# A change to a kernel

A Trainium2 kernel in raw Bass. Each change is traced through the code before it is run; then its result is given, and at the end why.

## The inputs

The reference program's inputs, by name, type and shape:

~~~text
L0_attn_x: float32 [4, 1024, 256]
L0_attn_w_qkv: float32 [6144, 256]
L0_attn_w_out: float32 [256, 2048]
L0_ffn_up_kernel: float32 [256, 1024]
L0_ffn_up_bias: float32 [1024]
L0_ffn_down_kernel: float32 [1024, 256]
L0_ffn_down_bias: float32 [256]
~~~

## The kernel

This version passes the check below. Parts that the changes do not touch are left out, as marked.

~~~python
import math
from contextlib import ExitStack
import numpy as np
import concourse.bass as bass
from concourse import mybir
F32 = mybir.dt.float32
F32R = mybir.dt.float32r
U32 = mybir.dt.uint32
ACT = mybir.ActivationFunctionType
ALU = mybir.AluOpType
AXX = mybir.AxisListType.X
BATCH, SEQ, DIM = 4, 1024, 256
HEADS, HEAD = 16, 128
FF = 1024
P = 128
TOK = BATCH * SEQ
TILES = TOK // P
BT = SEQ // P
CT = DIM // P
FT = FF // P
BLOCK = 32
SCALE = 1.0 / math.sqrt(HEAD)
EPS = 1e-5
HALF = SEQ // 2
PAIRS = BATCH * HEADS // 2
PAIRS_PER_SEQ = HEADS // 2
CHUNK = 2 * P
QUARTERS = SEQ // CHUNK
SEQ_CHUNKS = HEADS * QUARTERS
PAIR_GROUPS = 12
QUAD = 32
QUADS = P // QUAD
CHUNK_MOVES = 2 * QUADS
WCOLS = 6 * HEAD
MX_COLS = 2 * DIM * FF // P
ROUNDS = PAIRS // 2
SEQ_ROUNDS = PAIRS_PER_SEQ // 2
MX_STEP = MX_COLS // ROUNDS
LN_STEP = TILES // ROUNDS
MX_HALF = MX_COLS // 2
SPLIT = 2
def layer(nc, d):
    with ExitStack() as ctx:
        def sb(name, shape, dt=F32):
            return ctx.enter_context(nc.sbuf_tensor(name, shape, dt))
        def sem(name):
            return ctx.enter_context(nc.semaphore(name))
        def pb(name, shape):
            return ctx.enter_context(nc.psum_tensor(name, shape, F32))
        w_split = nc.dram_tensor("w_qkv_parts", [PAIRS_PER_SEQ, P, 2, CT, WCOLS], F32, kind="Internal").ap()
        wo_split = nc.dram_tensor("w_out_parts", [PAIRS_PER_SEQ, P, 2, 2, DIM], F32, kind="Internal").ap()
        ident = sb("ident", [P, P])
        cos = sb("cos", [P, SEQ])
# ... lines 54 to 65 left out
        p_hi = seq_parts[:, 3, 0].rearrange("p c s -> p (c s)")[:, 0:2 * SPLIT * CHUNK].rearrange(
            "p (s a j q) -> p s a j q", s=2, a=2 * QUADS, j=SPLIT)
        v_lo = seq_parts[:, 3, 1].rearrange("p c s -> p (c s)")[:, 0:4 * SPLIT * HEAD].rearrange(
            "p (b j d) -> p b j d", b=2, j=SPLIT)
        rope_a = sb("rope_a", [P, 2, HALF])
# ... lines 71 to 73 left out
        keys_first = sb("keys_first", [P, 2, 2 * QUADS, BT, QUAD], F32R)
# ... lines 75 to 107 left out
        slot_ps = pb("slot_ps", [P, 2, 512])
# ... lines 109 to 113 left out
        FIRST_BANKS = [w_ps[:, :], o_ps[:, :], s_ps[1][:, 0:512], s_ps[1][:, 512:1024], slot_ps[:, 0], slot_ps[:, 1],
# ... lines 115 to 118 left out
        PARTS = {"qk0": slice(0, 256), "qk1": slice(256, 512), "v": slice(512, 768)}
# ... lines 120 to 127 left out
        proj_ready = sem("proj_ready")
        rope_in = sem("rope_in")
        first_mult = sem("first_mult")
        first_sum = sem("first_sum")
        first_rotated_hi = sem("first_rotated_hi")
        rope_mult = sem("rope_mult")
        rope_sum = sem("rope_sum")
        rope_hi = sem("rope_hi")
        first_qk_dve = sem("first_qk_dve")
        qk_ready = sem("qk_ready")
        v_ready = sem("v_ready")
        v_lo_ready = sem("v_lo_ready")
        p_hi_ready = sem("p_hi_ready")
        p_lo_ready = sem("p_lo_ready")
        scores_ready = sem("scores_ready")
        max_ready = sem("max_ready")
        probs_ready = sem("probs_ready")
        blocks_turned = sem("blocks_turned")
        keys_moved = [sem(f"keys_moved{n}") for n in range(4)]
        o_ready = sem("o_ready")
# ... lines 148 to 189 left out
        GROUPS = {(2, 1): (0, "qk0", 0), (3, 1): (1, "qk0", 1), (4, 0): (2, "qk0", 2), (4, 1): (3, "v", 0),
                  (5, 0): (4, "qk0", 3), (6, 0): (5, "v", 1), (6, 1): (6, "qk1", 0), (7, 0): (7, "v", 2),
                  (7, 1): (8, "qk1", 1), (0, 0): (9, "qk1", 2), (0, 1): (10, "qk1", 3), (1, 0): (11, "v", 3)}
        FIRST_GROUPS = [(m, *g) for m, g in enumerate((("qk0", 0), ("qk0", 2), ("qk0", 1), ("qk0", 3), ("v", 0), ("v", 1),
                                                       ("qk1", 0), ("v", 2), ("qk1", 1)))]
        V_TILES = (1, 2, 0, 3)
        V_SPLIT = tuple(n for n in range(4) if V_TILES[n] < SPLIT // 2)
        USED = {"qk0": 5, "v": 12, "qk1": 11}
        LN_SLOT, MX_SLOT = (5, 1), (13, 1)
        MX_PARTS = {0: (2,), 2: (3,), 3: (4,), 6: (5,), 7: (6, 7), 8: (8, 9), 10: (10,), 11: (11,), 12: (12,), 15: (0, 1)}
        def group_at(k, slot, last):
            g = GROUPS.get((k % 8, slot))
            if g is None:
                return None
            ahead = k // 8 + (1 if k % 8 >= 2 else 0)
            if last and ahead > 1:
                return None
            return (*g, ahead)
        def qk_number(part, n):
            return n + (4 if part == "qk1" else 0)
        def qk_slot(part, n):
            return (0 if part == "qk0" else 1), 1 - n // 2, n % 2
        PEELED = 4
        def chunk_moves(i, k):
            return (i * 4 + k // 4 + 1) * (CHUNK_MOVES * 16)
        def steps(eng, step):
            for k in range(PEELED):
                step(0, k, True, False)
            with eng.Fori(0, ROUNDS - 1) as i:
                for k in range(PEELED, PEELED + 16):
                    if k < 16:
                        step(i, k, False, False)
                    else:
                        step(i + 1, k - 16, False, False)
            for k in range(PEELED, 18):
                step(ROUNDS - 1, k, False, True)
# ... lines 226 to 228 left out
            def rounds(i, splitting):
                for k in range(PEELED, PEELED + 16):
                    if k < 16:
                        step(i, k, False, False, splitting)
                    else:
                        step(i + 1, k - 16, False, False, splitting)
# ... lines 235 to 244 left out
        GROUPS_FF = TOK // HALF
        GT = HALF // P
        FIRST_HALVES = (slice(0, BT // 2), slice(BT // 2, BT))
        LN_COLS = slice(0, LN_STEP)
        def ln_tile(i):
            return (i * LN_STEP + BT) % TILES
        @block.sync
        def _(sp):
            def load_part(p, pw, part, first=False):
                if not first:
                    sp.wait_ge(w_ready[part], p * 16)
                sp.dma_start(w_raw[:, :, PARTS[part]], d["w_qkv"][pw][:, :, PARTS[part]]).then_inc(w_loaded[part], 16)
            def load_wo(p, pw, h, first=False):
                if not first:
                    sp.wait_ge(wo_ready[h], p * 16)
                sp.dma_start(wo_raw[:, h, :], d["w_out"][pw][:, h, :]).then_inc(wo_loaded[h], 16)
            def store_part(p, part):
                sp.wait_ge(w_ready[part], (p + 1) * 16)
                sp.dma_start(w_split[p][:, :, :, PARTS[part]],
                             w_parts[:, :, :, PARTS[part]].bitcast(F32)).then_inc(w_stored[part], 16)
            def store_wo(p, h):
                sp.wait_ge(wo_ready[h], (p + 1) * 16)
                sp.dma_start(wo_split[p][:, h], wo_parts[:, h].bitcast(F32)).then_inc(wo_stored[h], 16)
            def reload_part(p, part):
                sp.wait_ge(w_stored[part], PAIRS_PER_SEQ * 16)
                sp.wait_ge(proj_ready, (p - 1) * PAIR_GROUPS + USED[part])
                sp.dma_start(w_parts[:, :, :, PARTS[part]].bitcast(F32),
                             w_split[p % PAIRS_PER_SEQ][:, :, :, PARTS[part]]).then_inc(w_ready[part], 16)
            def reload_wo(p, h):
                sp.wait_ge(wo_stored[h], PAIRS_PER_SEQ * 16)
                sp.wait_ge(out_ready, p * 8 - (4 if h == 0 else 0))
                sp.dma_start(wo_parts[:, h].bitcast(F32), wo_split[p % PAIRS_PER_SEQ][:, h]).then_inc(wo_ready[h], 16)
            def load_x(b, half, part):
                cols, from_cols = slice(half * HALF, (half + 1) * HALF), bass.ds(b * SEQ + half * HALF, HALF)
                sp.dma_start(seq_parts[:, 0, part, :, cols].bitcast(F32), d["xnt"][part][:, :, from_cols]).then_inc(x_ready[half], 16)
            def load_y(b, c):
                sp.dma_start(y[:, 2 * c:2 * c + 2, :], d["x"][:, bass.ds(b * BT + 2 * c, 2), :]).then_inc(y_loaded[c], 16)
            def store_y(b, c):
                sp.wait_ge(y_added, b * SEQ_CHUNKS + (SEQ_CHUNKS - QUARTERS + 1 + c))
                sp.dma_start(d["y"][:, bass.ds(b * BT + 2 * c, 2), :], y[:, 2 * c:2 * c + 2, :]).then_inc(y_stored, 16)
            def load_ln(i):
                sp.dma_start(ln_x[:, :, :], d["x"][:, bass.ds(ln_tile(i), LN_STEP), :]).then_inc(ln_loaded, 16)
            def load_mx(i):
                sp.dma_start(mx_raw[:, :], d["mx_rows"][:, bass.ds(i * MX_STEP, MX_STEP)]).then_inc(mx_loaded, 16)
            def store_ln(i):
                sp.wait_ge(ln_lo_ready, i + 1)
                tok = bass.ds(ln_tile(i) * P, LN_STEP * P)
                sp.dma_start(d["xnt"][0][:, :, tok], ln_hi[:, :, :].bitcast(F32)).then_inc(ln_stored, 16)
                sp.dma_start(d["xnt"][1][:, :, tok], ln_lo[:, :, :].bitcast(F32)).then_inc(ln_stored, 16)
            def store_mx(i):
                sp.wait_ge(mx_copied, i + 1)
                sp.dma_start(d["mx"][:, bass.ds(i * MX_STEP, MX_STEP)], mx_turned[:, :]).then_inc(mx_stored, 16)
# ... lines 297 to 313 left out
            def move_tile(c, k, t):
                slot = k % 2
                sp.wait_ge(blocks_turned, c * 2 + t + 1)
                if t == 0 and c >= 2:
                    sp.wait_ge(o_ready, c - 1)
                for a in range(QUADS):
                    sp.dma_start(keys_first[:, slot, t * QUADS + a].rearrange("p j q -> p (j q)").bitcast(F32),
                                 turned_blocks[a * QUAD:(a + 1) * QUAD, slot, t].rearrange("p b j q -> p b (j q)")
                                 ).then_inc(keys_moved[k % 4], 16)
# ... lines 323 to 401 left out
            def load_seq(b):
                for part in range(2):
                    sp.dma_start(seq_parts[:, b % 3, part].bitcast(F32),
                                 d["xnt"][part][:, :, b * SEQ:(b + 1) * SEQ]).then_inc(seq_loaded[b], 16)
            def load_rows(g, n):
                sp.dma_start(y_in[:, n], d["y"][:, bass.ds(g * GT, GT), :]).then_inc(y_in_loaded[n], 16)
            def store_rows(g, n):
                sp.wait_ge(rows_ready, (g + 1) * 2)
                sp.dma_start(d["out"][:, bass.ds(g * GT, GT), :], y_out[:, n]).then_inc(out_stored[n], 16)
# ... lines 411 to 428 left out
        def rope_slot(p, m):
            if isinstance(p, int) and p == 0 and m in (2, 3):
                first_rows = turned_blocks[:, 1].rearrange("p t b j q -> p (t b j q)")[:, (m - 2) * SEQ:(m - 1) * SEQ]
                return first_rows[:, 0:HALF], first_rows[:, HALF:SEQ]
            return rope_a[:, m % 2, :], rope_b[:, m % 2, :]
        def by_remainder(a):
            return a.rearrange("p (j k b) -> p j b k", k=QUAD, b=QUADS)
        def as_remainders(a):
            return a.rearrange("p (j b k) -> p j b k", k=QUAD, b=QUADS)
        FIRST_ROTATED = 4
        FIRST_TAKEN = (0, 2, 1, 3)
        FIRST_PIECES = [(0, slice(0, HALF)), (2, slice(0, CHUNK)), (1, slice(0, HALF)), (2, slice(CHUNK, HALF)), (3, slice(0, HALF))]
        def first_piece(n):
            m, at = FIRST_PIECES[n]
            head, kind, half = qk_slot("qk0", m)
            cols = slice(half * HALF + at.start, half * HALF + at.stop)
            a, b = rope_slot(0, m)
            total, hi, lo = a[:, at], qk_hi[:, head, kind, cols], qk_lo[:, head, kind, cols]
            if kind == 1:
                total, hi, lo = by_remainder(total), as_remainders(hi), as_remainders(lo)
            return a[:, at], b[:, at], cols, total, hi, lo
        LN_OWN = 4
        @block.gpsimd
        def _(pool):
            def rotated_sum(p, part, n):
                m = qk_number(part, n)
                half = qk_slot(part, n)[2]
                cols = slice(half * HALF, (half + 1) * HALF)
                a, b = rope_a[:, m % 2, :], rope_b[:, m % 2, :]
                pool.wait_ge(rope_in, p * 8 + m + 1)
                nc.gpsimd.tensor_tensor(a, a, cos[:, cols], ALU.mult).then_inc(rope_mult, 1)
                nc.gpsimd.tensor_tensor(b, b, sin[:, cols], ALU.mult).then_inc(rope_mult, 1)
                pool.wait_ge(rope_mult, (p * 8 + m - FIRST_ROTATED) * 2 + 2)
                nc.gpsimd.tensor_tensor(a, a, b, ALU.add).then_inc(rope_sum, 1)
            def rotated_low(p, part, n):
                m = qk_number(part, n)
                head, kind, half = qk_slot(part, n)
                cols = slice(half * HALF, (half + 1) * HALF)
                pool.wait_ge(rope_hi, p * 8 + m - FIRST_ROTATED + 1)
                total, hi, lo = rope_a[:, m % 2, :], qk_hi[:, head, kind, cols], qk_lo[:, head, kind, cols]
                if kind == 1:
                    total, hi, lo = by_remainder(total), as_remainders(hi), as_remainders(lo)
                nc.gpsimd.tensor_tensor(lo, total, hi.bitcast(F32), ALU.subtract).then_inc(qk_ready, 1)
            def probs_low(c, k):
                slot = k % 2
                pool.wait_ge(p_hi_ready, c + 1)
                low = keys_first[:, slot, :, 0:SPLIT, :]
                nc.gpsimd.tensor_tensor(low, low.bitcast(F32), p_hi[:, slot, :, :, :].bitcast(F32),
                                        ALU.subtract).then_inc(p_lo_ready, 1)
            def w_low(p, part):
                cols = PARTS[part]
                pool.wait_ge(w_hi_ready[part], p + 1)
                nc.gpsimd.tensor_tensor(w_lo[:, :, cols], w_raw[:, :, cols], w_hi[:, :, cols].bitcast(F32),
                                        ALU.subtract).then_inc(w_ready[part], 16)
            def wo_low(p, h):
                pool.wait_ge(wo_hi_ready[h], p + 1)
                nc.gpsimd.tensor_tensor(wo_lo[:, h, :], wo_raw[:, h, :], wo_hi[:, h, :].bitcast(F32),
                                        ALU.subtract).then_inc(wo_ready[h], 16)
            def guess(n, at):
                pool.wait_ge(ln_var_ready, n + 1)
                nc.gpsimd.tensor_tensor(ln_guess[:, at], ln_var[:, at], minus_half[:, at], ALU.pow).then_inc(ln_guess_ready, 1)
            nc.gpsimd.memset(minus_half[:, :], -0.5).then_inc(half_ready, 1)
            pool.wait_ge(half_ready, 1)
            guess(0, FIRST_HALVES[0])
            guess(1, FIRST_HALVES[1])
            w_low(0, "v")
            w_low(0, "qk1")
            wo_low(0, 0)
            pool.wait_ge(const_loaded, 32)
            rotated_sum(0, "qk1", 0)
            def step(i, k, first, last, splitting):
# ... lines 500 to 502 left out
                        probs_low(c - 1, k - 1)
                    return
                k8 = k % 8
                p = i * 2 + k // 8
                more_pairs = not (last and k >= 8)
                more = splitting and not (isinstance(p, int) and p + 1 >= PAIRS_PER_SEQ)
                if not (first and k == 0):
                    probs_low(c - 1, k - 1)
                if k8 == 0:
                    rotated_low(p, "qk1", 0)
                    rotated_sum(p, "qk1", 1)
                    rotated_sum(p, "qk1", 2)
                if k8 == 1:
                    rotated_low(p, "qk1", 1)
                    rotated_low(p, "qk1", 2)
                    rotated_sum(p, "qk1", 3)
                if k8 == 2:
                    rotated_low(p, "qk1", 3)
                if k8 == 3 and more_pairs:
                    rotated_sum(p + 1, "qk0", 0)
                if k8 == 4 and more_pairs:
                    rotated_low(p + 1, "qk0", 0)
                    rotated_sum(p + 1, "qk0", 1)
                if k8 == 5 and more_pairs:
# ... lines 527 to 546 left out
            steps_splitting(pool, step)
            pool.wait_ge(bias_loaded, 32)
            with pool.Fori(0, GROUPS_FF // 2) as b:
                for n in range(2):
                    pool.wait_ge(y_in_loaded[n], (b + 1) * 16)
                    for t in range(GT):
                        ins = nc.gpsimd.tensor_tensor(y_in[:, n, t], y_in[:, n, t], down_bias[:, :], ALU.add)
                    ins.then_inc(y_biased, 1)
        @block.scalar
        def _(act):
            def w_high(p, part, first=False):
                cols = PARTS[part]
                act.wait_ge(w_loaded[part], (p + 1) * 16)
                if not first:
                    act.wait_ge(proj_ready, (p - 1) * 12 + USED[part])
                    act.wait_ge(w_stored[part], p * 16)
                nc.scalar.activation(w_hi[:, :, cols], w_raw[:, :, cols], ACT.Copy).then_inc(w_hi_ready[part], 1)
            def wo_high(p, h, first=False):
                act.wait_ge(wo_loaded[h], (p + 1) * 16)
                if not first:
                    act.wait_ge(out_ready, p * 8 - (4 if h == 0 else 0))
                    act.wait_ge(wo_stored[h], p * 16)
                nc.scalar.activation(wo_hi[:, h, :], wo_raw[:, h, :], ACT.Copy).then_inc(wo_hi_ready[h], 1)
            def take_group(p, place, part, n, parity, bank, first=False):
                act.wait_ge(proj_ready, p * 12 + place + 1)
                if part == "v":
                    at = 2 * V_TILES[n]
                    rows = v_hi[:, parity, at:at + 2, :] if n in V_SPLIT else v_rows[:, parity, at - SPLIT:at - SPLIT + 2, :]
                    nc.scalar.activation(rows, bank.rearrange("p (a b) -> p a b", a=2), ACT.Copy).then_inc(v_ready, 1)
                    return
                m = qk_number(part, n)
                if first and m == 4:
                    act.wait_ge(first_qk_dve, 1)
                elif first and m == 5:
                    act.wait_ge(first_qk_dve, 3)
                elif not (first and m < 4):
                    act.wait_ge(qk_ready, p * 8 + m - 1)
                scale = SCALE if n // 2 == 1 else 1.0
                a, b = rope_slot(p, m)
                h = HEAD // 2
                nc.scalar.activation(a, bank, ACT.Copy, scale=scale)
                nc.scalar.activation(b[0:h], bank[h:P], ACT.Copy, scale=scale)
                nc.scalar.activation(b[h:P], bank[0:h], ACT.Copy, scale=scale).then_inc(rope_in, 1)
            def rotated_high(p, part, n):
                m = qk_number(part, n)
                head, kind, half = qk_slot(part, n)
                act.wait_ge(rope_sum, p * 8 + m - FIRST_ROTATED + 1)
                total, hi = rope_a[:, m % 2, :], qk_hi[:, head, kind, half * HALF:(half + 1) * HALF]
                if kind == 1:
                    total, hi = by_remainder(total), as_remainders(hi)
                nc.scalar.activation(hi, total, ACT.Copy).then_inc(rope_hi, 1)
            def exponentials(t, k2, first=False):
                if not first:
                    act.wait_ge(blocks_turned, t - 3)
                act.wait_ge(max_ready, t + 1)
                col = k2 % 16
                nc.scalar.activation(probs[:, k2 % 4, :], s_ps[k2 % 2][:, :], ACT.Exp, bias=neg_max[:, col:col + 1],
                                     accum_out=row_sum[:, col:col + 1]).then_inc(probs_ready, 1)
            def probs_high(i, k):
                act.wait_ge(keys_moved[k % 4], chunk_moves(i, k))
                nc.scalar.activation(p_hi[:, k % 2], keys_first[:, k % 2, :, 0:SPLIT, :].bitcast(F32),
                                     ACT.Copy).then_inc(p_hi_ready, 1)
            def high_out(c, slot):
                act.wait_ge(o_ready, c + 1)
                nc.scalar.activation(o_hi[:, slot, :], o_ps[:, 0:CHUNK], ACT.Copy).then_inc(o_hi_ready, 1)
            def squares(n, x, at):
                act.wait_ge(ln_mean_ready, n + 1)
                for t in range(at.start, at.stop):
                    if t >= LN_STEP:
                        act.wait_ge(ln_sq_ready, t - LN_STEP + 1)
                    nc.scalar.activation(ln_xn[:, t % LN_STEP, :], x[:, t, :], ACT.Square, bias=ln_mean[:, t:t + 1],
                                         accum_out=ln_sq[:, t:t + 1]).then_inc(ln_sq_ready, 1)
            def mean(n, loaded):
                act.wait_ge(ln_loaded, loaded * 16)
                for t in range(LN_STEP):
                    ins = nc.scalar.activation(ln_xn[:, t, :], ln_x[:, t, :], ACT.Copy, scale=-1.0 / DIM,
                                               accum_out=ln_mean[:, t:t + 1])
                ins.then_inc(ln_mean_ready, 1)
            def normalise(n):
                act.wait_ge(ln_link, n * LN_OWN + 4)
                act.wait_ge(ln_sq_ready, (n - 2) * LN_STEP + BT + LN_STEP)
                for t in range(LN_STEP):
                    nc.scalar.activation(ln_xn[:, t, :], ln_x[:, t, :], ACT.Identity, bias=ln_mean[:, t:t + 1]).then_inc(ln_centred, 1)
                for t in range(LN_STEP):
                    act.wait_ge(ln_centred, (n - 2) * LN_STEP + t + 1)
                    ins = nc.scalar.activation(ln_xn[:, t, :], ln_xn[:, t, :], ACT.Identity, scale=ln_rstd[:, t:t + 1])
                ins.then_inc(ln_xn_ready, 1)
            def first_x_high(h):
                for c in range(CT):
                    act.wait_ge(first_turned, h * CT + c + 1)
                    cols = slice(h * HALF, (h + 1) * HALF)
                    nc.scalar.activation(x_hi[:, c, cols], s_ps[c][:, cols], ACT.Copy).then_inc(first_hi, 1)
            def first_take(m):
                place, part, n = FIRST_GROUPS[m]
                take_group(0, place, part, n, 0, FIRST_BANKS[m], True)
            def first_rotated_high(n):
                _, _, _, total, hi, _ = first_piece(n)
                act.wait_ge(first_sum, n + 1)
                nc.scalar.activation(hi, total, ACT.Copy).then_inc(first_rotated_hi, 1)
# ... lines 646 to 670 left out
            def step(i, k, first, last, splitting):
# ... lines 672 to 689 left out
                if k == 3 and not first:
                    act.wait_ge(ln_stored, i * 32)
                    act.wait_ge(mx_stored, i * 16)
                def take(slot, g):
                    take_group(i * 2 + g[3], *g[:3], g[3] % 2, slot_ps[:, slot])
                g_before = None if tail or (first and k == 0) else group_at(k - 1, 1, last)
                if g_before and k % 8 != 1:
                    take(1, g_before)
                if (k - 1, 1) == LN_SLOT:
                    act.wait_ge(ln_turned, i + 1)
                    nc.scalar.activation(ln_hi[:, :, :], slot_ps[:, 1].rearrange("p (a b) -> p a b", a=CT),
                                         ACT.Copy).then_inc(ln_hi_ready, 1)
                if (k - 1, 1) == MX_SLOT:
                    act.wait_ge(mx_turned_ready, i + 1)
                    nc.scalar.activation(mx_turned[:, :], slot_ps[:, 1, 0:MX_STEP], ACT.Copy).then_inc(mx_copied, 1)
                if not tail:
                    if k == 1:
                        mean(i + 2, i + 1)
                    if k == 2:
                        squares(i + 2, ln_x, LN_COLS)
                    if k == 5:
                        normalise(i + 2)
                    if not (last and k == 15):
                        exponentials(t + 2, 2 * k + 2, first and k == 0)
                    if k % 8 == 2:
                        rotated_high(p, "qk1", 3)
                    g = group_at(k, 0, last)
                    if g:
                        take(0, g)
                    if k % 8 == 1:
                        rotated_high(p, "qk1", 2)
                    if k % 8 == 1 and g_before:
# ... lines 722 to 738 left out
            def gelu(g, f, first):
                act.wait_ge(up_ready, g * FT + f + 1)
                if not (first and f < 2):
                    act.wait_ge(g_lo_ready, g * FT + f - 1)
                nc.scalar.activation(g_full[:, f % 2, :], up_ps[f % 2], ACT.Gelu_apprx_tanh,
                                     bias=up_bias[:, f:f + 1]).then_inc(gelu_ready, 1)
# ... lines 745 to 747 left out
                gelu(0, f, True)
            with act.Fori(1, GROUPS_FF) as g:
                for f in range(FT):
                    gelu(g, f, False)
        @block.vector
        def _(dve):
            def row_max(t, k2):
                dve.wait_ge(scores_ready, t + 1)
                nc.vector.tensor_reduce(neg_max[:, k2 % 16:k2 % 16 + 1], s_ps[k2 % 2][:, :], AXX, ALU.max,
                                        negate=True).then_inc(max_ready, 1)
            def turn(i, k, n, first):
                if n == 0 and not (first and k < 2):
                    dve.wait_ge(keys_moved[(k - 2) % 4], chunk_moves(i, k - 2))
                if n == 0 and first and k == 1:
                    dve.wait_ge(qk_ready, 4)
                dve.wait_ge(probs_ready, (i * 16 + k) * 2 + n + 1)
                nc.vector.transpose(turned_blocks[:, k % 2, n].rearrange("p b j q -> p j b q"),
                                    probs[:, (2 * k + n) % 4, :].rearrange("p (j b q) -> p j b q", b=QUADS, q=QUAD)
                                    ).then_inc(blocks_turned, 1)
            def invert(c, k2):
                dve.wait_ge(probs_ready, c * 2 + 2)
                at = slice(k2 % 16, k2 % 16 + 2)
                nc.vector.reciprocal(inv_sum[:, at], row_sum[:, at]).then_inc(inv_ready, 1)
            def v_low(p, parity, n, bank):
                at = 2 * V_TILES[n]
                dve.wait_ge(v_ready, p * 4 + n + 1)
                nc.vector.tensor_tensor(v_lo[:, parity, at:at + 2, :], bank.rearrange("p (a b) -> p a b", a=2),
                                        v_hi[:, parity, at:at + 2, :].bitcast(F32), ALU.subtract).then_inc(v_lo_ready, 1)
            def low_out(c, slot):
                dve.wait_ge(o_hi_ready, c + 1)
                nc.vector.tensor_tensor(o_lo[:, slot, :], o_ps[:, 0:CHUNK], o_hi[:, slot, :].bitcast(F32),
                                        ALU.subtract).then_inc(o_lo_ready, 1)
            def add_out(c, k, b):
                dve.wait_ge(out_ready, c + 1)
                dve.wait_ge(inv_ready, c + 1)
                dve.wait_ge(y_loaded[k % 4], (b + 1) * 16)
                for n in range(2):
                    col = (2 * k + n) % 16
                    rows = y[:, 2 * (k % 4) + n, :]
                    last = nc.vector.scalar_tensor_tensor(rows, w_ps[:, n * DIM:(n + 1) * DIM], inv_sum[:, col:col + 1],
                                                          rows, ALU.mult, ALU.add)
                last.then_inc(y_added, 1)
            def mean(n, x, at):
                nc.vector.tensor_reduce(ln_mean[:, at], x[:, at, :], AXX, ALU.add).then_inc(ln_sum_ready, 1)
                dve.wait_ge(ln_sum_ready, n + 1)
                nc.vector.tensor_scalar(ln_mean[:, at], ln_mean[:, at], -1.0 / DIM, None, ALU.mult).then_inc(ln_mean_ready, 1)
            def variance(at, squares_before):
                dve.wait_ge(ln_sq_ready, squares_before + at.stop - at.start)
                nc.vector.tensor_scalar(ln_var[:, at], ln_sq[:, at], 1.0 / DIM, EPS, ALU.mult,
                                        ALU.add).then_inc(ln_var_ready, 1)
            def newton(n, at):
                dve.wait_ge(ln_guess_ready, n + 1)
                nc.vector.tensor_tensor(ln_step[:, at], ln_guess[:, at], ln_guess[:, at], ALU.mult).then_inc(ln_link, 1)
                dve.wait_ge(ln_link, n * LN_OWN + 1)
                nc.vector.tensor_tensor(ln_step[:, at], ln_step[:, at], ln_var[:, at], ALU.mult).then_inc(ln_link, 1)
                dve.wait_ge(ln_link, n * LN_OWN + 2)
                nc.vector.tensor_scalar(ln_step[:, at], ln_step[:, at], -0.5, 1.5, ALU.mult, ALU.add).then_inc(ln_link, 1)
                dve.wait_ge(ln_link, n * LN_OWN + 3)
                nc.vector.tensor_tensor(ln_rstd[:, at], ln_guess[:, at], ln_step[:, at], ALU.mult).then_inc(ln_link, 1)
            def normalise(n, x, out, at):
                dve.wait_ge(ln_link, n * LN_OWN + 4)
                for t in range(at.start, at.stop):
                    last = nc.vector.tensor_scalar(out[:, t, :], x[:, t, :], ln_mean[:, t:t + 1], ln_rstd[:, t:t + 1],
                                                   ALU.add, ALU.mult)
                last.then_inc(ln_xn_ready, 1)
            blocks = lambda a: a[:, :].rearrange("p (a b) -> p a b", b=BLOCK)
            wide = lambda a: a[:, :].rearrange("p (a o) -> p a o", o=1).to_broadcast([P, MX_STEP // BLOCK, BLOCK])
            MX_OWN = 17
            def quantise(i, part):
                def link(n, ins):
                    ins.then_inc(mx_link, 1)
                    dve.wait_ge(mx_link, i * MX_OWN + n)
# ... lines 820 to 859 left out
            def first_mean(h):
                dve.wait_ge(y_loaded[2 * h], 16)
                dve.wait_ge(y_loaded[2 * h + 1], 16)
                mean(h, y, FIRST_HALVES[h])
            def first_x_low(h):
                for c in range(CT):
                    dve.wait_ge(first_hi, h * CT + c + 1)
                    cols = slice(h * HALF, (h + 1) * HALF)
                    nc.vector.tensor_tensor(x_lo[:, c, cols], s_ps[c][:, cols], x_hi[:, c, cols].bitcast(F32),
                                            ALU.subtract).then_inc(x_ready[h], 16)
            def rotated_first_sum(n):
                a, b, cols, _, _, _ = first_piece(n)
                dve.wait_ge(rope_in, FIRST_TAKEN.index(FIRST_PIECES[n][0]) + 1)
                nc.vector.tensor_tensor(a, a, cos[:, cols], ALU.mult).then_inc(first_mult, 1)
                nc.vector.tensor_tensor(b, b, sin[:, cols], ALU.mult).then_inc(first_mult, 1)
                dve.wait_ge(first_mult, 2 * n + 2)
                nc.vector.tensor_tensor(a, a, b, ALU.add).then_inc(first_sum, 1)
            def rotated_first_low(n):
                _, _, _, total, hi, lo = first_piece(n)
                dve.wait_ge(first_rotated_hi, n + 1)
                ins = nc.vector.tensor_tensor(lo, total, hi.bitcast(F32), ALU.subtract)
                if n < 4:
                    ins.then_inc(first_qk_dve, 1)
                else:
                    ins.then_inc(qk_ready, 4)
            first_mean(0)
            variance(FIRST_HALVES[0], 0)
# ... lines 887 to 892 left out
            nc.vector.tensor_tensor(w_lo[:, :, cols], w_raw[:, :, cols], w_hi[:, :, cols].bitcast(F32),
                                    ALU.subtract).then_inc(w_ready["qk0"], 16)
            first_x_low(0)
            newton(1, FIRST_HALVES[1])
# ... lines 897 to 915 left out
            def step(i, k, first, last):
# ... lines 917 to 921 left out
                    turn(i, k, 1, first)
                if has_out:
                    low_out(c - 2, k % 2)
                g = None if tail or (first and k == 0) else group_at(k - 1, 1, last)
                if g and g[1] == "v" and g[2] in V_SPLIT:
                    v_low(i * 2 + g[3], g[3] % 2, g[2], slot_ps[:, 1])
                if (k - 1, 1) == LN_SLOT:
                    dve.wait_ge(ln_hi_ready, i + 1)
                    nc.vector.tensor_tensor(ln_lo[:, :, :], slot_ps[:, 1].rearrange("p (a b) -> p a b", a=CT),
                                            ln_hi[:, :, :].bitcast(F32), ALU.subtract).then_inc(ln_lo_ready, 1)
                if not tail and not (last and k == 15):
                    row_max(t + 2, 2 * k + 2)
                if k == 2:
                    variance(LN_COLS, i * LN_STEP + BT)
                if not tail and not (last and k == 15):
                    row_max(t + 3, 2 * k + 3)
                g = None if tail else group_at(k, 0, last)
                if g and g[1] == "v" and g[2] in V_SPLIT:
                    v_low(i * 2 + g[3], g[3] % 2, g[2], slot_ps[:, 0])
                if has_out:
                    invert(c - 2, 2 * k - 4)
                    add_out(c - 2, (k - 2) % 16, (i // 4) if k >= 2 else ((i - 1) // 4))
                if not tail and not (last and k == 15):
                    turn(i, k + 1, 0, first)
                if k == 4:
                    newton(i + 2, LN_COLS)
# ... lines 948 to 956 left out
            def split_gelu(g, f, first):
                dve.wait_ge(gelu_ready, g * FT + f + 1)
                if not (first and f < 4):
                    dve.wait_ge(down_ready, g * FT + f - 3)
                nc.vector.tensor_copy(g_hi[:, f % 4, :], g_full[:, f % 2, :]).then_inc(g_hi_ready, 1)
                dve.wait_ge(g_hi_ready, g * FT + f + 1)
                nc.vector.tensor_tensor(g_lo[:, f % 4, :], g_full[:, f % 2, :], g_hi[:, f % 4, :].bitcast(F32),
                                        ALU.subtract).then_inc(g_lo_ready, 1)
            def sum_rows(g, n, h, rounds):
                if h == 0:
                    dve.wait_ge(y_stored, BATCH * QUARTERS * 16)
                    dve.wait_ge(down_ready, g * FT + FT)
                    dve.wait_ge(y_biased, g + 1)
                    if not (isinstance(rounds, int) and rounds == 0):
                        dve.wait_ge(out_stored[n], rounds * 16)
                rows = slice(2 * h, 2 * h + 2)
                nc.vector.tensor_tensor(y_out[:, n, rows], y_ps[n][:, rows], y_in[:, n, rows], ALU.add).then_inc(rows_ready, 1)
            def group(b, n):
                g, first = b * 2 + n, isinstance(b, int) and b == 0 and n == 0
                for f in range(FT):
                    split_gelu(g, f, first)
                    if f in (1, 2) and not first:
                        sum_rows(g - 1, 1 - n, f - 1, b if n == 1 else b - 1)
# ... lines 980 to 988 left out
        def _(pe):
            def chain(out, terms, inc=None):
                for n, (w, m) in enumerate(terms):
                    ins = nc.tensor.matmul(out, w, m, start=(n == 0), stop=(n == len(terms) - 1))
                if inc is not None:
                    ins.then_inc(inc, 1)
            def project(part, n, bank):
                if part == "v":
                    cols = PARTS["v"]
# ... lines 998 to 1012 left out
            def bank_free(i, k, slot, first, last):
                for kk in (k - 1, k - 2, k - 3):
# ... lines 1015 to 1023 left out
                    if g:
                        p = i * 2 + g[3] - (2 if kk < 0 else 0)
                        if g[1] == "v" and g[2] in V_SPLIT:
                            pe.wait_ge(v_lo_ready, p * len(V_SPLIT) + V_SPLIT.index(g[2]) + 1)
                        elif g[1] == "v":
                            pe.wait_ge(v_ready, p * 4 + g[2] + 1)
                        else:
                            pe.wait_ge(rope_in, p * 8 + qk_number(g[1], g[2]) + 1)
                        return
            def scores(k2, p, tile_ready):
                head = (k2 // 8) % 2
                if tile_ready:
                    pe.wait_ge(qk_ready, p * 8 + 4 * (head + 1))
                tile = (k2 % 8) * P
                q_hi, q_lo = qk_hi[:, head, 0, tile:tile + P], qk_lo[:, head, 0, tile:tile + P]
                for h in range(2):
                    keys = slice(h * HALF, (h + 1) * HALF)
                    k_hi, k_lo = qk_hi[:, head, 1, keys], qk_lo[:, head, 1, keys]
                    chain(s_ps[k2 % 2][:, keys], ((q_hi, k_hi), (q_hi, k_lo), (q_lo, k_hi)),
                          scores_ready if h == 1 else None)
            def values(i, k, first):
# ... lines 1045 to 1048 left out
                if k % 8 == 0:
                    pe.wait_ge(v_ready, p * 4 + 3)
                    pe.wait_ge(v_lo_ready, (p + 1) * len(V_SPLIT))
                parity, head, slot = (k // 8) % 2, (k // 4) % 2, k % 2
                cols = slice(head * HEAD, (head + 1) * HEAD)
                out = o_ps[:, 0:CHUNK]
                pe.wait_ge(p_hi_ready, c + 1)
                for kt in range(SPLIT):
                    nc.tensor.matmul(out, v_hi[:, parity, kt, cols], p_hi[:, slot, :, kt, :], start=(kt == 0), stop=False)
                    nc.tensor.matmul(out, v_lo[:, parity, kt, cols], p_hi[:, slot, :, kt, :], start=False, stop=False)
                pe.wait_ge(p_lo_ready, c + 1)
                for kt in range(SPLIT):
                    nc.tensor.matmul(out, v_hi[:, parity, kt, cols], keys_first[:, slot, :, kt, :], start=False, stop=False)
                if k % 8 == 0:
                    pe.wait_ge(v_ready, p * 4 + 4)
                for kt in range(SPLIT, BT):
                    last = nc.tensor.matmul(out, v_rows[:, parity, kt - SPLIT, cols], keys_first[:, slot, :, kt, :].bitcast(F32),
                                            start=False, stop=(kt == BT - 1))
                last.then_inc(o_ready, 1)
            def output(c, k, p, first):
# ... lines 1069 to 1072 left out
                else:
                    pe.wait_ge(v_lo_ready, len(V_SPLIT))
                if k % 4 == 0:
                    pe.wait_ge(wo_ready[head], (p + 1) * 16)
# ... lines 1077 to 1099 left out
            def down(b, n, f):
                pe.wait_ge(g_lo_ready, (b * 2 + n) * FT + f + 1)
                if f == 0 and b > 0:
                    pe.wait_ge(rows_ready, (b * 2 + n - 1) * 2)
                for t in range(GT):
                    for m, part in enumerate((g_hi, g_lo)):
                        ins = nc.tensor.matmul(y_ps[n][:, t, :], part[:, f % 4, t * P:(t + 1) * P], down_blocks[:, :, f, :],
                                               start=(f == 0 and m == 0 and t % 2 == 0),
                                               stop=(f == FT - 1 and m == 1 and t % 2 == 1))
                ins.then_inc(down_ready, 1)
            pe.wait_ge(ident_loaded, 16)
            xn_first = probs[:, 0:2, :].rearrange("p a (b c) -> p (a b) c", c=DIM)
            def first_transposes(h):
                pe.wait_ge(ln_xn_ready, h + 1)
                for c in range(CT):
                    for j in range(4):
                        at = h * HALF + j * P
                        ins = nc.tensor.transpose(s_ps[c][:, at:at + P], xn_first[:, h * 4 + j, c * P:(c + 1) * P], ident[:, :])
                    ins.then_inc(first_turned, 1)
            def first_project(m):
                _, part, n = FIRST_GROUPS[m]
                project(part, n, FIRST_BANKS[m])
# ... lines 1122 to 1132 left out
            first_project(5)
            pe.wait_ge(w_ready["qk1"], 16)
            pe.wait_ge(rope_in, 2)
            first_project(6)
            pe.wait_ge(first_qk_dve, 3)
            scores(0, 0, False)
            pe.wait_ge(rope_in, 4)
            scores(1, 0, False)
            first_project(7)
            pe.wait_ge(v_ready, 2)
            first_project(8)
            pe.wait_ge(first_qk_dve, 4)
            def step(i, k, first, last):
# ... lines 1146 to 1148 left out
                def next_scores(n):
                    if last and k == 15:
                        return
                    k2 = 2 * k + 2 + n
                    pe.wait_ge(probs_ready, t + n + 1)
                    scores(k2, i * 2 + k2 // 16, k2 % 8 == 0 or (first and k2 == 4))
                def slot(n):
# ... lines 1156 to 1171 left out
                    g = group_at(k, n, last)
                    if not g:
                        return
                    place, part, num, ahead = g
                    if first and k == 0:
                        if n == 0:
                            pe.wait_ge(v_ready, 1)
                        else:
                            pe.wait_ge(rope_in, 6)
                    else:
                        bank_free(i, k, n, first, last)
                    if num == 0:
                        pe.wait_ge(w_ready[part], (i * 2 + ahead + 1) * 16)
                    if place < 2 and ahead == 2:
                        pe.wait_ge(x_ready[place], ((i + 1) // 4 + 1) * 32)
                    project(part, num, bank)
                if tail:
# ... lines 1189 to 1200 left out
            def group(b, n, final):
                for f in range(FT):
                    if f < FT - 2:
                        up(b, n, f + 2)
                    elif n == 0:
                        up(b, 1, f + 2 - FT)
                    elif not final:
                        up(b + 1, 0, f + 2 - FT)
                    down(b, n, f)
            pe.wait_ge(mx_w_loaded[1], 48)
            pe.wait_ge(probs_ready, TOK * HEADS // P)
            pe.wait_ge(rope_in, PAIRS * 8)
            pe.wait_ge(v_ready, PAIRS * 4)
            pe.wait_ge(mx_copied, ROUNDS)
            for b in range(BATCH):
# ... lines 1216 to 1219 left out
def _rope_tables():
    inv = (np.float32(1.0) / np.power(np.float32(10000.0), np.arange(0, HEAD, 2, dtype=np.float32) / np.float32(HEAD))).astype(np.float32)
    angle = (np.arange(SEQ, dtype=np.float32)[None, :] * inv[:, None]).astype(np.float32)
    cos, sin = np.cos(angle.astype(np.float64)), np.sin(angle.astype(np.float64))
    return np.concatenate([cos, cos]).astype(np.float32), np.concatenate([-sin, sin]).astype(np.float32)
def build(nc, ins, outs):
    d = dict(ins)
    d["xnt"] = nc.dram_tensor("xnt_parts", [2, P, CT, TOK], F32, kind="Internal").ap()
    d["mx"] = nc.dram_tensor("mx_blocks", [P, MX_COLS], F32, kind="Internal").ap()
    d["y"] = nc.dram_tensor("x_plus_attention", [P, TILES, DIM], F32, kind="Internal").ap()
    d["out"] = outs["out"].rearrange("(t p) c -> p t c", p=P)
    d["x"] = ins["x"].rearrange("(t p) c -> p t c", p=P)
    layer(nc, d)
def kernel(L0_attn_x, L0_attn_w_qkv, L0_attn_w_out, L0_ffn_up_kernel, L0_ffn_up_bias, L0_ffn_down_kernel, L0_ffn_down_bias):
    import concourse.bacc as bacc
    from concourse.bass_utils import run_bass_kernel_spmd
    A = np.ascontiguousarray
    cos, sin = _rope_tables()
    w = np.asarray(L0_attn_w_qkv).reshape(3, HEADS // 2, 2, HEAD, CT, P)
    cols = [w[0, :, 0], w[1, :, 0], w[0, :, 1], w[1, :, 1], w[2, :, 0], w[2, :, 1]]
# ... lines 1240 to 1253 left out
    ins = {n: nc.dram_tensor(f"in_{n}", a.shape, mybir.dt.from_np(a.dtype), kind="ExternalInput").ap() for n, a in arrays.items()}
    outs = {"out": nc.dram_tensor("out_dram", (TOK, DIM), F32, kind="ExternalOutput").ap()}
# ... lines 1256 to 1259 left out
~~~

## The check

Each version is built for the chip and then run in the instruction-level simulator with its race detector on. The run must end, and the outputs must be finite and agree with the reference within bounds. A version can fail by a data race, a semaphore race, a deadlock, NaN or inf, wrong values, a read of memory that it has not written, or a refusal by the build. The simulator fills memory that was never written with NaN and refuses most reads of bytes that still belong to an earlier tile.

## Change 1, to the kernel above

~~~diff
--- before.py
+++ after.py
@@ -38,7 +38,7 @@
 MX_STEP = MX_COLS // ROUNDS
 LN_STEP = TILES // ROUNDS
 MX_HALF = MX_COLS // 2
-SPLIT = 2
+FRONT_TILES, SPLIT = 2, 4
 def layer(nc, d):
     with ExitStack() as ctx:
         def sb(name, shape, dt=F32):
@@ -131,6 +131,7 @@
         first_sum = sem("first_sum")
         first_rotated_hi = sem("first_rotated_hi")
         rope_mult = sem("rope_mult")
+        rope_product = sem("rope_product")
         rope_sum = sem("rope_sum")
         rope_hi = sem("rope_hi")
         first_qk_dve = sem("first_qk_dve")
@@ -138,7 +139,8 @@
         v_ready = sem("v_ready")
         v_lo_ready = sem("v_lo_ready")
         p_hi_ready = sem("p_hi_ready")
-        p_lo_ready = sem("p_lo_ready")
+        p_lo_front = sem("p_lo_front")
+        p_lo_back = sem("p_lo_back")
         scores_ready = sem("scores_ready")
         max_ready = sem("max_ready")
         probs_ready = sem("probs_ready")
@@ -194,6 +196,8 @@
                                                        ("qk1", 0), ("v", 2), ("qk1", 1)))]
         V_TILES = (1, 2, 0, 3)
         V_SPLIT = tuple(n for n in range(4) if V_TILES[n] < SPLIT // 2)
+        FRONT, BACK = slice(0, FRONT_TILES), slice(FRONT_TILES, SPLIT)
+        FROM_BANK = (6, 7)
         USED = {"qk0": 5, "v": 12, "qk1": 11}
         LN_SLOT, MX_SLOT = (5, 1), (13, 1)
         MX_PARTS = {0: (2,), 2: (3,), 3: (4,), 6: (5,), 7: (6, 7), 8: (8, 9), 10: (10,), 11: (11,), 12: (12,), 15: (0, 1)}
@@ -450,15 +454,20 @@
         LN_OWN = 4
         @block.gpsimd
         def _(pool):
+            def rope_mults(p, m):
+                return p * (16 - len(FROM_BANK)) + ((m - FIRST_ROTATED) * 2 + 2 - sum(f <= m for f in FROM_BANK))
             def rotated_sum(p, part, n):
                 m = qk_number(part, n)
                 half = qk_slot(part, n)[2]
                 cols = slice(half * HALF, (half + 1) * HALF)
                 a, b = rope_a[:, m % 2, :], rope_b[:, m % 2, :]
                 pool.wait_ge(rope_in, p * 8 + m + 1)
-                nc.gpsimd.tensor_tensor(a, a, cos[:, cols], ALU.mult).then_inc(rope_mult, 1)
+                if m in FROM_BANK:
+                    pool.wait_ge(rope_product, p * len(FROM_BANK) + FROM_BANK.index(m) + 1)
+                else:
+                    nc.gpsimd.tensor_tensor(a, a, cos[:, cols], ALU.mult).then_inc(rope_mult, 1)
                 nc.gpsimd.tensor_tensor(b, b, sin[:, cols], ALU.mult).then_inc(rope_mult, 1)
-                pool.wait_ge(rope_mult, (p * 8 + m - FIRST_ROTATED) * 2 + 2)
+                pool.wait_ge(rope_mult, rope_mults(p, m))
                 nc.gpsimd.tensor_tensor(a, a, b, ALU.add).then_inc(rope_sum, 1)
             def rotated_low(p, part, n):
                 m = qk_number(part, n)
@@ -472,9 +481,12 @@
             def probs_low(c, k):
                 slot = k % 2
                 pool.wait_ge(p_hi_ready, c + 1)
-                low = keys_first[:, slot, :, 0:SPLIT, :]
-                nc.gpsimd.tensor_tensor(low, low.bitcast(F32), p_hi[:, slot, :, :, :].bitcast(F32),
-                                        ALU.subtract).then_inc(p_lo_ready, 1)
+                low = keys_first[:, slot, :, FRONT, :]
+                nc.gpsimd.tensor_tensor(low, low.bitcast(F32), p_hi[:, slot, :, FRONT, :].bitcast(F32),
+                                        ALU.subtract).then_inc(p_lo_front, 1)
+                low = keys_first[:, slot, :, BACK, :]
+                nc.gpsimd.tensor_tensor(low, low.bitcast(F32), p_hi[:, slot, :, BACK, :].bitcast(F32),
+                                        ALU.subtract).then_inc(p_lo_back, 1)
             def w_low(p, part):
                 cols = PARTS[part]
                 pool.wait_ge(w_hi_ready[part], p + 1)
@@ -506,6 +518,8 @@
                 p = i * 2 + k // 8
                 more_pairs = not (last and k >= 8)
                 more = splitting and not (isinstance(p, int) and p + 1 >= PAIRS_PER_SEQ)
+                if k8 == 2:
+                    rotated_low(p, "qk1", 3)
                 if not (first and k == 0):
                     probs_low(c - 1, k - 1)
                 if k8 == 0:
@@ -516,8 +530,6 @@
                     rotated_low(p, "qk1", 1)
                     rotated_low(p, "qk1", 2)
                     rotated_sum(p, "qk1", 3)
-                if k8 == 2:
-                    rotated_low(p, "qk1", 3)
                 if k8 == 3 and more_pairs:
                     rotated_sum(p + 1, "qk0", 0)
                 if k8 == 4 and more_pairs:
@@ -571,8 +583,9 @@
                 act.wait_ge(proj_ready, p * 12 + place + 1)
                 if part == "v":
                     at = 2 * V_TILES[n]
+                    tiles = bank.rearrange("p (a b) -> p a b", a=2)
                     rows = v_hi[:, parity, at:at + 2, :] if n in V_SPLIT else v_rows[:, parity, at - SPLIT:at - SPLIT + 2, :]
-                    nc.scalar.activation(rows, bank.rearrange("p (a b) -> p a b", a=2), ACT.Copy).then_inc(v_ready, 1)
+                    nc.scalar.activation(rows, tiles, ACT.Copy).then_inc(v_ready, 1)
                     return
                 m = qk_number(part, n)
                 if first and m == 4:
@@ -584,7 +597,8 @@
                 scale = SCALE if n // 2 == 1 else 1.0
                 a, b = rope_slot(p, m)
                 h = HEAD // 2
-                nc.scalar.activation(a, bank, ACT.Copy, scale=scale)
+                if m not in FROM_BANK:
+                    nc.scalar.activation(a, bank, ACT.Copy, scale=scale)
                 nc.scalar.activation(b[0:h], bank[h:P], ACT.Copy, scale=scale)
                 nc.scalar.activation(b[h:P], bank[0:h], ACT.Copy, scale=scale).then_inc(rope_in, 1)
             def rotated_high(p, part, n):
@@ -703,6 +717,8 @@
                     act.wait_ge(mx_turned_ready, i + 1)
                     nc.scalar.activation(mx_turned[:, :], slot_ps[:, 1, 0:MX_STEP], ACT.Copy).then_inc(mx_copied, 1)
                 if not tail:
+                    if k % 8 == 2:
+                        rotated_high(p, "qk1", 3)
                     if k == 1:
                         mean(i + 2, i + 1)
                     if k == 2:
@@ -711,8 +727,6 @@
                         normalise(i + 2)
                     if not (last and k == 15):
                         exponentials(t + 2, 2 * k + 2, first and k == 0)
-                    if k % 8 == 2:
-                        rotated_high(p, "qk1", 3)
                     g = group_at(k, 0, last)
                     if g:
                         take(0, g)
@@ -751,6 +765,12 @@
                     gelu(g, f, False)
         @block.vector
         def _(dve):
+            def rotated_product(p, part, n, bank):
+                m = qk_number(part, n)
+                half = qk_slot(part, n)[2]
+                dve.wait_ge(rope_in, p * 8 + m + 1)
+                nc.vector.scalar_tensor_tensor(rope_a[:, m % 2, :], bank, SCALE if n // 2 == 1 else 1.0,
+                                               cos[:, half * HALF:(half + 1) * HALF], ALU.mult, ALU.mult).then_inc(rope_product, 1)
             def row_max(t, k2):
                 dve.wait_ge(scores_ready, t + 1)
                 nc.vector.tensor_reduce(neg_max[:, k2 % 16:k2 % 16 + 1], s_ps[k2 % 2][:, :], AXX, ALU.max,
@@ -925,6 +945,7 @@
                 g = None if tail or (first and k == 0) else group_at(k - 1, 1, last)
                 if g and g[1] == "v" and g[2] in V_SPLIT:
                     v_low(i * 2 + g[3], g[3] % 2, g[2], slot_ps[:, 1])
+                g_before = g
                 if (k - 1, 1) == LN_SLOT:
                     dve.wait_ge(ln_hi_ready, i + 1)
                     nc.vector.tensor_tensor(ln_lo[:, :, :], slot_ps[:, 1].rearrange("p (a b) -> p a b", a=CT),
@@ -938,6 +959,9 @@
                 g = None if tail else group_at(k, 0, last)
                 if g and g[1] == "v" and g[2] in V_SPLIT:
                     v_low(i * 2 + g[3], g[3] % 2, g[2], slot_ps[:, 0])
+                for n, taken in ((1, g_before), (0, g)):
+                    if taken and taken[1] != "v" and qk_number(taken[1], taken[2]) in FROM_BANK:
+                        rotated_product(i * 2 + taken[3], taken[1], taken[2], slot_ps[:, n])
                 if has_out:
                     invert(c - 2, 2 * k - 4)
                     add_out(c - 2, (k - 2) % 16, (i // 4) if k >= 2 else ((i - 1) // 4))
@@ -1028,7 +1052,10 @@
                         elif g[1] == "v":
                             pe.wait_ge(v_ready, p * 4 + g[2] + 1)
                         else:
-                            pe.wait_ge(rope_in, p * 8 + qk_number(g[1], g[2]) + 1)
+                            m = qk_number(g[1], g[2])
+                            pe.wait_ge(rope_in, p * 8 + m + 1)
+                            if m in FROM_BANK:
+                                pe.wait_ge(rope_product, p * len(FROM_BANK) + FROM_BANK.index(m) + 1)
                         return
             def scores(k2, p, tile_ready):
                 head = (k2 // 8) % 2
@@ -1056,7 +1083,8 @@
                 for kt in range(SPLIT):
                     nc.tensor.matmul(out, v_hi[:, parity, kt, cols], p_hi[:, slot, :, kt, :], start=(kt == 0), stop=False)
                     nc.tensor.matmul(out, v_lo[:, parity, kt, cols], p_hi[:, slot, :, kt, :], start=False, stop=False)
-                pe.wait_ge(p_lo_ready, c + 1)
+                pe.wait_ge(p_lo_front, c + 1)
+                pe.wait_ge(p_lo_back, c + 1)
                 for kt in range(SPLIT):
                     nc.tensor.matmul(out, v_hi[:, parity, kt, cols], keys_first[:, slot, :, kt, :], start=False, stop=False)
                 if k % 8 == 0:
@@ -1175,7 +1203,7 @@
                     place, part, num, ahead = g
                     if first and k == 0:
                         if n == 0:
-                            pe.wait_ge(v_ready, 1)
+                            pe.wait_ge(v_lo_ready, 1)
                         else:
                             pe.wait_ge(rope_in, 6)
                     else:
~~~

### Trace

1. Diff, hunk by hunk.
- Constants: `SPLIT` 2 to 4, new `FRONT_TILES` = 2. This sizes `p_hi`, `v_lo` and the loops over key tiles.
- Semaphores: `rope_product`, `p_lo_front` and `p_lo_back` added, `p_lo_ready` removed.
- `FRONT`, `BACK` and `FROM_BANK = (6, 7)` added. `V_SPLIT` now takes two n.
- Pool: `rope_mults`; `rotated_sum` skips the cos multiply for m 6 and 7; `probs_low` makes two subtractions; `rotated_low(p,"qk1",3)` moves ahead of `probs_low`.
- Scalar: `tiles` is a rename; m 6 and 7 no longer copy `a`; `rotated_high(p,"qk1",3)` moves ahead of `exponentials`.
- Vector: `rotated_product` reads `slot_ps` and `cos` and writes `rope_a`.
- Tensor: `bank_free` also waits on `rope_product`; `values` waits on two semaphores; the first slot 0 reuse waits `v_lo_ready` 1 instead of `v_ready` 1.

2. Do the shapes fit? `seq_parts[:, 3, 0]` flattens to 2 * 1024 = 2048 elements. `p_hi` takes 2*4*256 = 2048, divided as 2*8*4*32. `v_lo` takes 4*4*128 = 2048, as 2*4*256. Both fill their halves exactly. The declarations of `v_hi` and `v_rows`, and any other alias of `seq_parts[:, 3]`, are left out, so no space sum is formed. `FRONT` is 0:2 and `BACK` is 2:4, which together cover what `p_hi` and the loops over `SPLIT` read.

3. Who writes each V tile? `V_TILES = (1, 2, 0, 3)` and the limit is now 2, so `V_SPLIT = (0, 2)`. n=0 writes `v_hi` tiles 2:4 and n=2 writes 0:2. n=1 writes `v_rows` at 4-4 = 0 and n=3 at 6-4 = 2. `values` waits `v_ready, p * 4 + 3`, which covers n 0 to 2, and `v_lo_ready, (p + 1) * 2`. The last tiles wait for `p * 4 + 4`. Vector order in steady state is n=0 in step 5 (group (4,1)), then n=2 in step 7 (group (7,0)). `V_SPLIT.index` gives 0 and 1, so the counts 2p+1 and 2p+2 match.

4. Is the old `v_lo` of that parity still being read when it is rewritten? Group (4,1) of pair p+1 is projected after the tensor queue has issued the values of pair p-1. The Trainium skill's tensor engine page says matmuls start and complete in program order. `v_low` waits `v_ready`, which follows `proj_ready`. Ordered.

5. First pair. `FIRST_BANKS[4]` is `slot_ps[:, 0]` and holds ("v", 0), now read by both scalar and vector. `pe.wait_ge(v_lo_ready, 1)` before group (0,0) protects that second read, provided n=0 is the first low part. The vector prologue that must call `v_low` for n=0 and n=2 is left out. The printed `pe.wait_ge(v_lo_ready, len(V_SPLIT))` in `output` scales with the set; no printed line shows a missing call.

6. Probabilities. `probs_high` copies `0:SPLIT` into `p_hi`. Before that it waits `keys_moved`, whose moves wait `o_ready, c - 1`, so the values of chunk c-2 have finished with both `p_hi` and `keys_first` of the slot. Pool's two subtractions wait `p_hi_ready`, so the scalar read precedes them. Tensor waits `p_lo_front` and `p_lo_back`, each at c+1, each incremented once per chunk. Tiles 4 to 7 are read from `keys_first` unmodified. No printed use of `p_lo_ready` remains.

7. `rope_mults` by hand. p=0: m=4 gives 2; m=5 gives 4; m=6 gives 6-1 = 5, and the increments are 2+2+1 = 5; m=7 gives 8-2 = 6. p=1: m=0 gives 14-6 = 8, which is 6+2; m=7 gives 14+8-2 = 20, which is 6+14. Later pairs add 14 each. The counts hold.

8. Is the product legal, and fed? `scalar_tensor_tensor` has one PSUM input, `bank` [P,512], an immediate, one SBUF input, `cos` [P,512], and an fp32 SBUF output. The skill's PSUM page allows one PSUM tensor input on the vector engine. The scale that `a` lost on scalar is supplied by the immediate; `b` keeps its own.

9. Could it overwrite `rope_a` early? For m=6 scalar waits `qk_ready, p * 8 + 5`, which means the low part of m=4 is done with slot 0; for m=7 it waits 8p+6, so m=5 is done with slot 1. `rotated_product` waits `rope_in, p * 8 + m + 1`, so it inherits this and also comes after the scalar reads of the same bank. Pool waits `rope_product` before its add. Closed.

10. Counts of `rope_product`. Group (0,0) is m=6, handled in vector step 0; group (0,1) is m=7, handled in step 1 through `g_before`. In the last round k=8 has ahead = 1, so it is kept. Each pair gives two, 6 then 7. The tensor waits 2p+1 and 2p+2 agree.

11. Bank reuse. Slot 0 is next used by (1,0): `bank_free` looks at k-1 and meets the new wait. Slot 1 is next used by (2,1) through k-2. In the last round MX at (13,1) finds no group in k-1 to k-3. There, vector's step 9 product precedes later `row_max`, whose `max_ready` leads to an `exponentials` and `probs_ready`, which tensor waits for in `next_scores`. The feed-forward start waits for all `probs_ready`, which covers it by the same chain.

12. Deadlock through the new vector wait? In step 0 vector has already issued `row_max` t+2 and t+3 before the product. Scalar's take of m=6 needs `exponentials(t+2)`, projection 10 and pool's low part of m=4. Pool's preceding `probs_low(c-1)` needs the turns of the previous step. None sits behind the product in vector's queue. In step 1 scalar's take of m=7 follows `rotated_high(p,"qk1",2)`, which needs pool's sum of m=6 and so the step 0 product. That is acyclic too.

13. The moves at k%8 == 2. Pool's `rotated_low` of m=7 needs scalar's `rotated_high`, which needs pool's sum from step 1, which needs vector's step 1 product. Values of c-2 need `probs_low` from pool step 1, not step 2. No cycle in the printed lines.

14. The tightest spot is v n=0 at (4,1) followed by LN at (5,1). If LN calls `bank_free`, tensor now waits in step 5 for `v_low` of vector step 5, which follows `low_out(c - 2, ...)` and therefore `values`. Whether slot 1 comes after `values` in the tensor step is left out. However, vector's `row_max(t+2)` also follows `low_out`, and `exponentials(t+2)` needs it, so values have to run early in the step; that order avoids the cycle.

15. Weighing. No printed line gives a fault. The riskiest new access is the vector write of `rope_a` with its read of `slot_ps`, closed by `dve.wait_ge(rope_in, p * 8 + m + 1)` and the `rope_product` wait in `bank_free`. What remains uncertain is the unseen vector prologue for n=0 and the slot order in step 5. The forecast is a pass.

Verdict before the run: it passes the check (chance of passing: 77 in 100).

### Result

The version passed the check. It also gave the right result on a Trainium2 chip.

## Why change 1 passed

A near version failed with a data race:

~~~text
PsumBankConflict: PSUM bank conflict (core 0): Activation READ(slot_ps) and the earlier DVE READ(slot_ps) both use PSUM bank 4, partitions 64-95, and nothing orders them: the earlier instruction is DVE instruction #56 and engine Activation is only synchronized with DVE instructions through #54.
[cut]
~~~

From that version to this one:

~~~diff
--- before.py
+++ after.py
@@ -456,5 +456,5 @@
         def _(pool):
             def rope_mults(p, m):
-                return (p * 8 + m - FIRST_ROTATED) * 2 + 2 - p * len(FROM_BANK) - sum(f <= m for f in FROM_BANK)
+                return p * (16 - len(FROM_BANK)) + ((m - FIRST_ROTATED) * 2 + 2 - sum(f <= m for f in FROM_BANK))
             def rotated_sum(p, part, n):
                 m = qk_number(part, n)
@@ -766,9 +766,8 @@
         @block.vector
         def _(dve):
-            def rotated_product(p, part, n, place, bank):
+            def rotated_product(p, part, n, bank):
                 m = qk_number(part, n)
                 half = qk_slot(part, n)[2]
-                dve.wait_ge(proj_ready, p * PAIR_GROUPS + place + 1)
-                dve.wait_ge(qk_ready, p * 8 + m - 1)
+                dve.wait_ge(rope_in, p * 8 + m + 1)
                 nc.vector.scalar_tensor_tensor(rope_a[:, m % 2, :], bank, SCALE if n // 2 == 1 else 1.0,
                                                cos[:, half * HALF:(half + 1) * HALF], ALU.mult, ALU.mult).then_inc(rope_product, 1)
@@ -947,6 +946,5 @@
                 if g and g[1] == "v" and g[2] in V_SPLIT:
                     v_low(i * 2 + g[3], g[3] % 2, g[2], slot_ps[:, 1])
-                if g and g[1] != "v" and qk_number(g[1], g[2]) in FROM_BANK:
-                    rotated_product(i * 2 + g[3], g[1], g[2], g[0], slot_ps[:, 1])
+                g_before = g
                 if (k - 1, 1) == LN_SLOT:
                     dve.wait_ge(ln_hi_ready, i + 1)
@@ -962,6 +960,7 @@
                 if g and g[1] == "v" and g[2] in V_SPLIT:
                     v_low(i * 2 + g[3], g[3] % 2, g[2], slot_ps[:, 0])
-                if g and g[1] != "v" and qk_number(g[1], g[2]) in FROM_BANK:
-                    rotated_product(i * 2 + g[3], g[1], g[2], g[0], slot_ps[:, 0])
+                for n, taken in ((1, g_before), (0, g)):
+                    if taken and taken[1] != "v" and qk_number(taken[1], taken[2]) in FROM_BANK:
+                        rotated_product(i * 2 + taken[3], taken[1], taken[2], slot_ps[:, n])
                 if has_out:
                     invert(c - 2, 2 * k - 4)
~~~

The weakest place is the new vector read in `rotated_product`. Scalar still reads the same bank for `b[0:h]` and `b[h:P]`, so vector and scalar now share one `slot_ps` bank. `dve.wait_ge(rope_in, p * 8 + m + 1)` keeps them apart, because `rope_in` is incremented by the last of scalar's reads. The bank's next group waits for `rope_product` in `bank_free`.

The near version waited only for `proj_ready` and `qk_ready`. Those order the projection and the reuse of `rope_a`, but not scalar's reads. Its message names exactly an Activation READ and an earlier DVE READ of `slot_ps` in PSUM bank 4, partitions 64-95, with Activation synchronized only through DVE #54 while the reader is #56. #56 is likely the product. The PSUM skill page gives the rule: two engines may not use one bank and quadrant at once, reads against reads included.

The later call position matters too. At k % 8 == 1 scalar takes m=7 only after `exponentials(t + 2, ...)`, which needs `row_max(t + 2, ...)`. The old slot 1 call stood before that `row_max`, so the new wait there would close a cycle (not run). The `rope_mults` rewrite gives equal counts.

The trace in hindsight. The forecast was right. Step 9 decided it: the `rope_in` wait puts the product after scalar's reads of the same bank. Steps 10 and 11 follow the bank's reuse, and step 12 shows why the product may wait after `row_max`. Step 14 reasons too far: `row_max(t + 2)` after `low_out` only places the values before the next step's scores, which wait for `probs_ready` of that `exponentials`; it does not place them before slot 1 of the same step. Recounted: `rope_mults` gives 2, 4, 5, 6 for pair 0, then 8 and 20 for m=0 and m=7 of pair 1; `rope_product` reaches 2p+1 and 2p+2. Step 5 rested on the left-out vector prologue, step 14 on left-out slot and `values` lines, and step 2 on the left-out declaration of `seq_parts`. The pass settles those doubts for the simulator, and the correct chip run agrees.

To carry over. When a second engine starts reading a PSUM bank and quadrant that another engine still reads, check that something orders the two reads, such as a wait that covers that engine's last read, not only a wait on the matmul that filled the bank, and check that the wait stands after any work the other engine needs first.
